# Vector-engine ordering in the token-shift stage of the fused attention and channel-mix kernel

A Trainium2 kernel in raw Bass for eight cores, reviewed for correctness before it was run.

## The reference

~~~python
import numpy as np
import jax
import jax.numpy as jnp
def _softmax(x, axis=-1):
    return jax.nn.softmax(x, axis=axis)
def _gelu(x):
    return jax.nn.gelu(x, approximate=True)
def _silu(x):
    return jax.nn.silu(x)
def _sigmoid(x):
    return jax.nn.sigmoid(x)
def _layernorm(x, axis=-1, eps=1e-5):
    m = jnp.mean(x, axis=axis, keepdims=True)
    v = jnp.var(x, axis=axis, keepdims=True)
    return (x - m) / jnp.sqrt(v + eps)
def _scatter_add(tgt, idx, src, axis=0):
    return tgt.at[idx].add(src)
def _segment_sum(src, seg, n):
    return jax.ops.segment_sum(src, seg, n)
kernel_name = 'mk_seq_postln_d1_jaxref_1024_7abbf6'
def setup_inputs(seed: int = 0):
    np.random.seed(seed)
    _w = jnp.asarray
    def _L0_attn_setup():
        import jax, jax.numpy as jnp
        import numpy as np
        D_MODEL = 1024
        N_HEADS = 16
        HEAD_DIM = D_MODEL // N_HEADS
        EPS = 1e-06
        def _split_heads(x):
            b, s, d = x.shape
            return x.reshape(b, s, N_HEADS, HEAD_DIM).transpose(0, 2, 1, 3)
        key = jax.random.key(seed)
        ks = jax.random.split(key, 10)
        s = 0.02
        return {'sequence': jax.random.normal(ks[0], (4, 2048, D_MODEL), dtype=jnp.float32), 'ln_gamma': jnp.ones((D_MODEL,), jnp.float32), 'ln_beta': jnp.zeros((D_MODEL,), jnp.float32), 'Wq': jax.random.normal(ks[1], (D_MODEL, D_MODEL), jnp.float32) * s, 'bq': jnp.zeros((D_MODEL,), jnp.float32), 'Wk': jax.random.normal(ks[2], (D_MODEL, D_MODEL), jnp.float32) * s, 'bk': jnp.zeros((D_MODEL,), jnp.float32), 'Wv': jax.random.normal(ks[3], (D_MODEL, D_MODEL), jnp.float32) * s, 'bv': jnp.zeros((D_MODEL,), jnp.float32), 'Wo': jax.random.normal(ks[4], (D_MODEL, D_MODEL), jnp.float32) * s, 'bo': jnp.zeros((D_MODEL,), jnp.float32), 'mu': jnp.zeros((1, 1, 1, 1), jnp.float32)}
    _L0_attn_in = _L0_attn_setup()
    def _L0_ffn_setup():
        import jax, jax.numpy as jnp
        import numpy as np
        DIM = 1024
        def _reference_tuple_inner(x, W_r, W_k, W_v, mu_r, mu_k):
            B, T, C = x.shape
            x_prev = jnp.concatenate([jnp.zeros((B, 1, C), x.dtype), x[:, :-1, :]], axis=1)
            xr = mu_r * x + (1.0 - mu_r) * x_prev
            xk = mu_k * x + (1.0 - mu_k) * x_prev
            r = jax.nn.sigmoid(jnp.einsum('btc,dc->btd', xr, W_r))
            k = jnp.einsum('btc,dc->btd', xk, W_k)
            k_act = jnp.square(jax.nn.relu(k))
            out = r * jnp.einsum('btc,dc->btd', k_act, W_v)
            new_state = x[:, -1, :]
            return (out, new_state)
        key = jax.random.key(seed)
        ks = jax.random.split(key, 6)
        B, T, C = (8, 2048, DIM)
        x = jax.random.normal(ks[0], (B, T, C), dtype=jnp.float32)
        s = 1.0 / np.sqrt(C)
        W_r = jax.random.uniform(ks[1], (C, C), jnp.float32, -s, s)
        W_k = jax.random.uniform(ks[2], (C, C), jnp.float32, -s, s)
        W_v = jax.random.uniform(ks[3], (C, C), jnp.float32, -s, s)
        mu_r = jax.random.uniform(ks[4], (C,), jnp.float32)
        mu_k = jax.random.uniform(ks[5], (C,), jnp.float32)
        return {'x': x, 'W_r': W_r, 'W_k': W_k, 'W_v': W_v, 'mu_r': mu_r, 'mu_k': mu_k}
    _L0_ffn_in = _L0_ffn_setup()
    _d = {
        "L0_attn_sequence": _L0_attn_in["sequence"],
        "L0_attn_ln_gamma": _L0_attn_in["ln_gamma"],
        "L0_attn_ln_beta": _L0_attn_in["ln_beta"],
        "L0_attn_Wq": _L0_attn_in["Wq"],
        "L0_attn_bq": _L0_attn_in["bq"],
        "L0_attn_Wk": _L0_attn_in["Wk"],
        "L0_attn_bk": _L0_attn_in["bk"],
        "L0_attn_Wv": _L0_attn_in["Wv"],
        "L0_attn_bv": _L0_attn_in["bv"],
        "L0_attn_Wo": _L0_attn_in["Wo"],
        "L0_attn_bo": _L0_attn_in["bo"],
        "L0_attn_mu": _L0_attn_in["mu"],
        "L0_ffn_W_r": _L0_ffn_in["W_r"],
        "L0_ffn_W_k": _L0_ffn_in["W_k"],
        "L0_ffn_W_v": _L0_ffn_in["W_v"],
        "L0_ffn_mu_r": _L0_ffn_in["mu_r"],
        "L0_ffn_mu_k": _L0_ffn_in["mu_k"],
    }
    _x0 = _d["L0_attn_sequence"]
    _d["L0_attn_sequence"] = jax.random.normal(jax.random.fold_in(jax.random.key(seed), 1), (2, 8192, 1024), dtype=_x0.dtype)
    del _x0
    return _d
def reference(L0_attn_sequence, L0_attn_ln_gamma, L0_attn_ln_beta, L0_attn_Wq, L0_attn_bq, L0_attn_Wk, L0_attn_bk, L0_attn_Wv, L0_attn_bv, L0_attn_Wo, L0_attn_bo, L0_attn_mu, L0_ffn_W_r, L0_ffn_W_k, L0_ffn_W_v, L0_ffn_mu_r, L0_ffn_mu_k):
    def _L0_attn_ref(sequence, ln_gamma, ln_beta, Wq, bq, Wk, bk, Wv, bv, Wo, bo, mu):
        import jax, jax.numpy as jnp
        import numpy as np
        D_MODEL = 1024
        N_HEADS = 16
        HEAD_DIM = D_MODEL // N_HEADS
        EPS = 1e-06
        def _split_heads(x):
            b, s, d = x.shape
            return x.reshape(b, s, N_HEADS, HEAD_DIM).transpose(0, 2, 1, 3)
        mean = jnp.mean(sequence, axis=-1, keepdims=True)
        var = jnp.mean(jnp.square(sequence - mean), axis=-1, keepdims=True)
        x = (sequence - mean) / jnp.sqrt(var + EPS) * ln_gamma + ln_beta
        q = _split_heads(x @ Wq.T + bq)
        k = _split_heads(x @ Wk.T + bk)
        v = _split_heads(x @ Wv.T + bv)
        scale = HEAD_DIM ** 0.5
        scores = jnp.einsum('bhqd,bhkd->bhqk', q, k) / scale
        scores = jax.nn.sigmoid(scores - mu) * jnp.exp(scores)
        scores = scores / jnp.sum(scores, axis=-1, keepdims=True)
        out = jnp.einsum('bhqk,bhkd->bhqd', scores, v)
        b, h, s, hd = out.shape
        out = out.transpose(0, 2, 1, 3).reshape(b, s, h * hd)
        return out @ Wo.T + bo
    def _L0_ffn_ref(x, W_r, W_k, W_v, mu_r, mu_k):
        import jax, jax.numpy as jnp
        import numpy as np
        DIM = 1024
        def _reference_tuple_inner(x, W_r, W_k, W_v, mu_r, mu_k):
            B, T, C = x.shape
            x_prev = jnp.concatenate([jnp.zeros((B, 1, C), x.dtype), x[:, :-1, :]], axis=1)
            xr = mu_r * x + (1.0 - mu_r) * x_prev
            xk = mu_k * x + (1.0 - mu_k) * x_prev
            r = jax.nn.sigmoid(jnp.einsum('btc,dc->btd', xr, W_r))
            k = jnp.einsum('btc,dc->btd', xk, W_k)
            k_act = jnp.square(jax.nn.relu(k))
            out = r * jnp.einsum('btc,dc->btd', k_act, W_v)
            new_state = x[:, -1, :]
            return (out, new_state)
        return _reference_tuple_inner(x, W_r, W_k, W_v, mu_r, mu_k)[0]
    x = L0_attn_sequence
    x = _layernorm(x + _L0_attn_ref(x, L0_attn_ln_gamma, L0_attn_ln_beta, L0_attn_Wq, L0_attn_bq, L0_attn_Wk, L0_attn_bk, L0_attn_Wv, L0_attn_bv, L0_attn_Wo, L0_attn_bo, L0_attn_mu), axis=-1)
    x = _layernorm(x + _L0_ffn_ref(x, L0_ffn_W_r, L0_ffn_W_k, L0_ffn_W_v, L0_ffn_mu_r, L0_ffn_mu_k), axis=-1)
    return x
~~~

## The kernel before

This version failed with a data race:

~~~text
RaceCondition: Single-core race (core 0)
WRITE(lastc) without proper synchronization with prior op READ(lastc) which is DVE instruction #2202, but this WRITE is only synchronized with DVE instructions through #2200.
Prior Instruction I-33005 : DVE TensorCopy out=[dt.float32@yt0_set:[[513, 128], [1, 1]]] in=[dt.float32@lastc_set:[[8, 128], [1, 1]]] 
Current Instruction I-33006 : DVE TensorCopy out=[dt.float32@lastc_set:[[8, 128], [1, 1]]] in=[dt.float32@bg1_set+511:[[512, 128], [1, 1]]] 
~~~

Parts that the change does not touch are left out, as marked.

~~~python
import numpy as np
from collections import deque
from contextlib import ExitStack
import concourse.bass as bass
import concourse.mybir as mybir
from concourse.bass_utils import run_bass_kernel_spmd
F32 = mybir.dt.float32
BF16 = mybir.dt.bfloat16
I32 = mybir.dt.int32
AX = mybir.AluOpType
AF = mybir.ActivationFunctionType
D = 1024
NB = 8
S = 8192
TOKQ = 2048
NG = S // 512
NC = TOKQ // 512
KS = S // 128
VW = 192
MAGIC = float(0x5F3759DF)
PAUSE = None
class Mark:
# ... lines 23 to 25 left out
class Line:
# ... lines 27 to 30 left out
    def wait(self, *toks):
        for tok in toks:
# ... lines 33 to 35 left out
            if v > self.met.get(m, 0):
                self.met[m] = v
                self.ops.append(lambda e, m=m, v=v: e.wait_ge(m.sem, v))
    def run(self, f):
        self.ops.append(f)
    def sig(self, f, mark=None, n=1):
# ... lines 42 to 44 left out
        return (m, m.v)
    def step(self, f):
        tok = self.sig(f)
        self.wait(tok)
# ... lines 49 to 70 left out
def act(out, in_, func, **kw):
    return lambda e: e.activation(out, in_, func, **kw)
def cp(out, in_):
    return lambda e: e.tensor_copy(out, in_)
def ts(out, in_, s1, s2, op0, op1=None):
# ... lines 76 to 82 left out
def build():
    nc = bass.Bass(target_bir_lowering=False, trn_type="TRN2")
    def ext_in(n, shape):
        return nc.dram_tensor(n, shape, F32, kind="ExternalInput").ap()
    def hbm(n, shape):
        return nc.dram_tensor(n, shape, BF16, kind="Internal").ap()
# ... lines 89 to 96 left out
    out_d = nc.dram_tensor("out", [TOKQ, D], F32, kind="ExternalOutput").ap()
# ... lines 98 to 101 left out
    with ExitStack() as big:
        E = big.enter_context
        def sb(stack, n, shape, dt=F32):
            return stack.enter_context(nc.sbuf_tensor(n, shape, dt))
        def marks(n, k):
            return [Mark(E(nc.semaphore(f"{n}{i}"))) for i in range(k)]
        PE, DVE, ACT, POOL, SP = (Line(m) for m in marks("eng", 5))
# ... lines 109 to 121 left out
        attx = sb(big, "attx", [128, NB], BF16)
        lastc = sb(big, "lastc", [128, NB])
        stat = sb(big, "stat", [128, 4, 2, 6])
        mv = sb(big, "mv", [128, 4, 2])
# ... lines 126 to 154 left out
        for idt in (idf, idb):
            POOL.step(lambda e, t=idt: e.memset(t[:], 0.0))
            tok_id = POOL.step(lambda e, t=idt: e.affine_select(
                out=t[:], in_=t[:], compare_op=AX.not_equal, fill=1.0, base=0,
                pattern=[[-1, 128]], channel_multiplier=1))
        DVE.run(lambda e: e.memset(oner[:], 1.0))
        DVE.run(lambda e: e.memset(onef[:], 1.0))
        DVE.run(lambda e: e.memset(qx[:], 0.0))
        DVE.wait(tok_const)
        tok_mub = DVE.sig(ts(mub[:], mu_sb[:], -0.5, None, AX.mult))
        def newton(k, eps, par, rows=128):
            r = slice(0, rows)
            DVE.step(ts(rv[r, 0:k], mv[r, 0:k, 1], eps, None, AX.add))
            DVE.step(ts(ry[r, 0:k].bitcast(I32), rv[r, 0:k].bitcast(I32),
                        -0.5, MAGIC, AX.mult, AX.add))
            DVE.step(ts(rh[r, 0:k], rv[r, 0:k], -0.5, None, AX.mult))
            yield
            for it in range(3):
                DVE.step(tt(rt[r, 0:k], ry[r, 0:k], ry[r, 0:k], AX.mult))
                DVE.step(tt(rt[r, 0:k], rt[r, 0:k], rh[r, 0:k], AX.mult))
                o = ry[r, 0:k] if it < 2 else rs[r, par, 0:k]
                DVE.step(stt(o, rt[r, 0:k], 1.5, ry[r, 0:k], AX.add, AX.mult))
                yield
            return DVE.step(stt(rn[r, par, 0:k], mv[r, 0:k, 0], -1.0, rs[r, par, 0:k],
                                AX.mult, AX.mult))
        st_k, st_v, st_q, st_x = {}, {}, {}, {}
# ... lines 181 to 211 left out
        def prep(q, ring):
            for w in ("wk", "wv", "wq"):
# ... lines 214 to 225 left out
                for i in range(2):
                    for c in range(NB):
                        f = mm(ring.banks[b][:, i:i + 1], wst[w][:, c, 128 * i:128 * (i + 1)],
                               col["bet"][:, c:c + 1], c == 0, c == NB - 1)
                        if c < NB - 1 or i == 0:
                            PE.run(f)
                        else:
                            tp = PE.sig(f)
# ... lines 234 to 241 left out
        def proj_rows(q, g, x, ring, w, i, bias, dst, book):
# ... lines 243 to 245 left out
            for c in range(NB):
                f = mm(ring.banks[b], wbf[q % 2][w][:, c, 128 * i:128 * (i + 1)],
                       xnt[x][:, c, :], c == 0, c == NB - 1)
                if c < NB - 1:
                    PE.run(f)
                else:
                    tok = PE.sig(f)
# ... lines 253 to 261 left out
        def proj_v(q, g, x, ring):
            e = nev[1] % 2
            nev[1] += 1
            for h in range(2):
                b = ring.take()
                PE.wait(ring.free[b], wok[(q, "wv")])
                for jj in range(2):
                    j = 2 * h + jj
                    for c in range(NB):
# ... lines 271 to 273 left out
                        if jj == 0 or c < NB - 1:
                            PE.run(f)
                        else:
                            tok = PE.sig(f)
# ... lines 278 to 281 left out
                src = ring.banks[b].rearrange("p (m t x) -> p m t x", m=4, t=2)
                ring.free[b] = DVE.sig(cp(dst, src))
                yield (0, 0.7)
            POOL.wait(ring.free[b])
# ... lines 286 to 291 left out
        def proj_x(q, x, ring):
            b = ring.take()
            PE.wait(ring.free[b])
            for i in range(2):
                for c in range(NB):
                    f = mm(ring.banks[b][:, i:i + 1], wbf[q % 2]["wq"][:, c, 128 * i:128 * (i + 1)],
                           xnt[x][:, c, 511:512], c == 0, c == NB - 1)
                    if i == 0 or c < NB - 1:
                        PE.run(f)
                    else:
                        tok = PE.sig(f)
# ... lines 303 to 324 left out
        NT = S // 128
        with ExitStack() as pro:
            xb = [sb(pro, f"xb{i}", [128, D]) for i in range(8)]
            xn = [sb(pro, f"xn{i}", [128, D], BF16) for i in range(4)]
            trp = [pro.enter_context(nc.psum_tensor(f"trp{i}", [128, 1024], BF16))
                   for i in range(2)]
            pring = Ring([pro.enter_context(nc.psum_tensor(f"pj{i}", [128, 512], F32))[:]
# ... lines 332 to 347 left out
            for s in range(NT + 14):
                if s < NT:
# ... lines 350 to 353 left out
                    DVE.wait(tok)
                    DVE.step(lambda e, s=s: e.bn_aggr(
                        mv[:, s % 4, :], stat[:, s % 4, :, :].rearrange("p a b -> p (a b)")))
                    if s % 4 == 3:
# ... lines 358 to 368 left out
                if 0 <= t < NT:
# ... lines 370 to 376 left out
                    for b2 in range(NB):
                        f = tr(trp[t % 2][:, 128 * b2:128 * (b2 + 1)],
                               xn[t % 4][:, 128 * b2:128 * (b2 + 1)], idb[:])
                        if b2 < NB - 1:
                            PE.run(f)
                        else:
                            x_tr[t] = PE.sig(f)
# ... lines 384 to 415 left out
        sc = [ps.enter_context(nc.psum_tensor(f"sc{i}", [128, 1024], F32)) for i in range(2)]
        op = [ps.enter_context(nc.psum_tensor(f"op{i}", [128, 512], F32)) for i in range(2)]
        ring = Ring([ps.enter_context(nc.psum_tensor(f"bg{i}", [128, 512], F32))[:]
# ... lines 419 to 441 left out
        def extra():
# ... lines 443 to 448 left out
            for p in range(NB):
# ... lines 450 to 453 left out
                for g in range(NG):
# ... lines 455 to 459 left out
                    for j in range(4):
# ... lines 461 to 463 left out
                        if j < 3:
                            PE.run(f)
                        else:
                            kx_rd[g % 2] = PE.sig(f)
                        yield (150, 0)
                yield PAUSE
                ACT.wait(kx_rd[1], tok_w)
                ACT.run(act(tx[:], ring.banks[b][:, 0:128], AF.Tanh, bias=mub[:], scale=0.0625))
                ring.free[b] = ACT.sig(act(ex[:], ring.banks[b][:, 0:128], AF.Exp, scale=0.125))
                yield PAUSE
# ... lines 474 to 478 left out
                for g in range(NG):
# ... lines 480 to 482 left out
                    for j in range(4):
# ... lines 484 to 486 left out
                        if j < 3:
                            PE.run(f)
                        else:
                            vx_rd[g % 2] = PE.sig(f)
                        yield (220, 0)
                DVE.wait(vx_rd[1])
                ring.free[b] = DVE.step(cp(sx[:], ring.banks[b][0:2, 0:VW]))
                DVE.step(lambda e: e.reciprocal(rx[:], sx[:, 64:65]))
                tok = DVE.sig(ts(sx[:], sx[:], rx[:], None, AX.mult))
                yield (0, 0.9)
                b = ring.take()
                PE.wait(ring.free[b], tok, tok_id)
                PE.run(mm(ring.banks[b][:, 0:1], sx[:, 0:128], idf[0:2, 0:1], True, True))
                tok = PE.sig(mm(ring.banks[b][:, 1:2], sx[:, 64:192], idf[0:2, 1:2], True, True))
                yield PAUSE
                DVE.wait(tok)
                DVE.run(cp(attx[0:64, p:p + 1], ring.banks[b][0:64, 0:1]))
                ring.free[b] = DVE.sig(cp(attx[64:128, p:p + 1], ring.banks[b][64:128, 1:2]))
                yield (0, 0.2)
        units = [(p, c) for p in range(NB) for c in (0, 1)]
        units += [(p, c) for c in (2, 3) for p in range(NB)]
        NU = len(units)
        NS = NU * KS
# ... lines 510 to 527 left out
        def scores(n):
# ... lines 529 to 532 left out
            for h in range(2):
# ... lines 534 to 536 left out
                if h == 0:
                    PE.run(f)
                else:
                    PE.sig(f, m1)
        def weights(n):
            ACT.wait((m1, n + 1))
            if n >= 4:
                ACT.wait((s1, n - 3))
            ACT.run(act(tb[n % 4][:], sc[n % 2][:], AF.Tanh, bias=mub[:], scale=0.0625))
            ACT.sig(act(eb[n % 4][:], sc[n % 2][:], AF.Exp, scale=0.125), a2)
        def product(n):
# ... lines 548 to 551 left out
        def values(n):
# ... lines 553 to 556 left out
            for h in range(2):
                f = mm(op[h][:], vb[G % 4][:, VW * j + 64 * h:VW * j + 64 * h + 128],
                       wb[n % 4][:, 512 * h:512 * (h + 1)], k == 0, k == KS - 1)
                if h == 0:
                    PE.run(f)
                else:
                    PE.sig(f, m2)
        def take_sums(u):
            DVE.wait((m2, (u + 1) * KS))
            DVE.run(cp(s0[:], op[0][:]))
            o_ok[0] = DVE.step(cp(s1b[:], op[1][:]))
        def epilogue(u):
            p, c = units[u]
            DVE.run(cp(dn[0:64, :], s0[64:128, :]))
            DVE.step(cp(dn[64:128, :], s1b[0:64, :]))
            yield (0, 1.1)
            for i in range(4):
# ... lines 574 to 577 left out
            DVE.wait(tok, att_rd.get(c - 3))
            DVE.run(tt(a[0:64, p, :], s0[0:64, :], dn[0:64, :], AX.mult))
            att_ok[(c, p)] = DVE.sig(tt(a[64:128, p, :], s1b[64:128, :], dn[64:128, :], AX.mult))
            yield (0, 1.2)
# ... lines 582 to 586 left out
            except StopIteration:
                q.popleft()
                return (0, 0)
            return r
        def behind(pe_max, dve_max):
            debt[0] = max(0.0, debt[0] - pe_max)
            debt[1] = max(0.0, debt[1] - dve_max)
            while epis and debt[1] < dve_max:
                r = advance(epis)
                debt[1] += r[1]
            while jobs and debt[0] < pe_max and debt[1] < dve_max:
                r = advance(jobs)
                if r is PAUSE:
                    break
                debt[0] += r[0]
                debt[1] += r[1]
        def until(key, book):
            while key not in book:
                advance(jobs)
        def slot(n):
            if (n + 10) % 4 == 0 and 0 <= (n + 10) // 4 < NU * NG:
                G = (n + 10) // 4
                if G % NG == 0:
                    until((units[G // NG][0], NG - 1), st_v)
                load_k(G)
            if (n + 8) % 4 == 0 and 0 <= (n + 8) // 4 < NU * NG:
                load_v((n + 8) // 4)
            if (n + 12) % KS == 0 and 0 <= (n + 12) // KS < NU:
                load_q((n + 12) // KS)
            if 0 <= n < NS:
                weights(n)
            if n >= 1:
                values(n - 1)
                if n % KS == 0:
                    take_sums(n // KS - 1)
                    epis.append(epilogue(n // KS - 1))
            if 0 <= n < NS:
                product(n)
                behind(1250, 0.75)
            if 0 <= n + 2 < NS:
                scores(n + 2)
        HALF = 16 * KS
        jobs.append(passes())
        jobs.append(extra())
        for n in range(-12, HALF):
            slot(n)
        while jobs:
            advance(jobs)
        first_end = [(PE.mark, PE.mark.v), (DVE.mark, DVE.mark.v), (ACT.mark, ACT.mark.v)]
        first_end += [(m, m.v) for m in dKE + dVE + dXS + dXN + dKX + dVX + list(dW.values())]
        flush()
        first.close()
        wf = {w: sb(ps, "w_" + w, [128, NB, D], BF16) for w in ("wo", "wr", "wkf", "wvf")}
        y = [sb(ps, f"y{i}", [128, D]) for i in range(4)]
        xr = [sb(ps, f"xr{i}", [128, D]) for i in range(2)]
        yt = [sb(ps, f"yt{i}", [128, 513]) for i in range(2)]
        df = sb(ps, "df", [128, 512])
        xrt = sb(ps, "xrt", [128, NB, 512], BF16)
        xkt = sb(ps, "xkt", [128, NB, 512], BF16)
        th = [sb(ps, f"th{i}", [128, D], BF16) for i in range(4)]
        ka = sb(ps, "ka", [128, NB, 512], BF16)
        tm = [sb(ps, f"tm{i}", [128, 512]) for i in range(2)]
        boe = sb(ps, "boe", [1, D], BF16)
        dF = {w: m for w, m in zip(wf, marks("df", 4))}
        dR, dO = marks("dr", 2), marks("do", 4)
        wf_ok = {}
        y_st = [None] * 4
        par = [0]
        def load_wf():
            POOL.wait(*first_end)
            SP.wait(*first_end)
            DVE.wait(*first_end)
            ACT.wait(*first_end)
            for w in wf:
                for c in range(NB):
                    wf_ok[w] = POOL.dma(dF[w], wf[w][:, c, :], wf_d[w][:, D * c:D * (c + 1)])
        def run_newton(k, eps, rows=128):
            par[0] ^= 1
            it = newton(k, eps, par[0], rows)
            while True:
                try:
                    next(it)
                except StopIteration as stop:
                    return stop.value
                yield (0, 0.3)
        def prev_row():
            SP.dma(dR[0], xr[0][0:1, :], bo_d)
            ld = SP.dma(dR[0], xr[1][0:1, :], xkv_d[S - 1:S, :])
            PE.wait(wf_ok["wo"])
            for lhs, what in ((bve, 0), (attx, 1)):
                for h in range(2):
                    f = slice(512 * h, 512 * (h + 1))
                    b = ring.take()
                    PE.wait(ring.free[b])
                    for p in range(NB):
                        m = mm(ring.banks[b][0:1, :], lhs[:, p:p + 1], wf["wo"][:, p, f],
                               p == 0, p == NB - 1 and what == 0)
                        if p < NB - 1 or what:
                            PE.run(m)
                        else:
                            tok = PE.sig(m)
                        yield (512, 0)
                    if what:
                        PE.wait(bo_ok)
                        tok = PE.sig(mm(ring.banks[b][0:1, :], oner[0:1, 0:1], boe[0:1, f],
                                        False, True))
                    DVE.wait(tok, ld)
                    if what == 0:
                        bo_ok = DVE.sig(tt(boe[0:1, f], ring.banks[b][0:1, :], xr[0][0:1, f], AX.add))
                        ring.free[b] = bo_ok
                    else:
                        ring.free[b] = DVE.step(tt(y[0][0:1, f], ring.banks[b][0:1, :],
                                                   xr[1][0:1, f], AX.add))
                        DVE.step(lambda e, h=h, f=f: e.bn_stats(stat[0:1, 0, h, :], y[0][0:1, f]))
                    yield (0, 1.2)
            DVE.step(lambda e: e.bn_aggr(mv[0:1, 0, :],
                                         stat[0:1, 0, :, :].rearrange("p a b -> p (a b)")))
            yield from run_newton(1, 1e-5, 1)
            DVE.step(ts(y[0][0:1, :], y[0][0:1, :], rs[0:1, par[0], 0:1], rn[0:1, par[0], 0:1],
                        AX.mult, AX.add))
            tok = DVE.step(ts(y[0][0:1, :], y[0][0:1, :], msk[0:1, :], None, AX.mult))
            yield (0, 2.0)
            b = ring.take()
            PE.wait(ring.free[b], tok)
            for c in range(NB):
                f = mm(ring.banks[b][:, c:c + 1], y[0][0:1, 128 * c:128 * (c + 1)], onef[0:1, 0:1],
                       True, True)
                if c < NB - 1:
                    PE.run(f)
                else:
                    tok = PE.sig(f)
            yield PAUSE
            DVE.wait(tok)
            ring.free[b] = DVE.sig(cp(lastc[:], ring.banks[b][:, 0:NB]))
        def norm_tiles(eps, outs, toks):
            yield from run_newton(4, eps)
            for i in range(4):
                for h in range(2):
                    f = slice(512 * h, 512 * (h + 1))
                    toks[i] = DVE.sig(ts(outs[i][:, f], y[i][:, f], rs[:, par[0], i:i + 1],
                                         rn[:, par[0], i:i + 1], AX.mult, AX.add))
                    yield (0, 0.4)
        def stats_of(i, h, tok):
            f = slice(512 * h, 512 * (h + 1))
            DVE.wait(tok)
            tok = DVE.sig(lambda e: e.bn_stats(stat[:, i, h, :], y[i][:, f]))
            if h == 1:
                DVE.wait(tok)
                DVE.step(lambda e: e.bn_aggr(mv[:, i, :],
                                             stat[:, i, :, :].rearrange("p a b -> p (a b)")))
        def ffn(c, t0):
            a = att[c % 3]
            x_ld = {}
            xr_rd = [None, None]
            def load_r(i):
                SP.wait(xr_rd[i % 2])
                r0 = 512 * c + 128 * i
                x_ld[i] = SP.dma(dR[i % 2], xr[i % 2][:], xkv_d[r0:r0 + 128, :])
            SP.wait(t0)
            load_r(0)
            load_r(1)
            for p in range(NB):
                while (c, p) not in att_ok:
                    yield PAUSE
            PE.wait(att_ok[(c, NB - 1)])
            for i in range(4):
                for h in range(2):
                    f = slice(512 * h, 512 * (h + 1))
                    b = ring.take()
                    PE.wait(ring.free[b])
                    for p in range(NB):
                        PE.run(mm(ring.banks[b], a[:, p, 128 * i:128 * (i + 1)],
                                  wf["wo"][:, p, f], p == 0, False))
                        yield (512, 0)
                    tok = PE.sig(mm(ring.banks[b], oner[0:1, 0:128], boe[0:1, f], False, True))
                    DVE.wait(tok, x_ld[i], y_st[i])
                    ring.free[b] = DVE.sig(tt(y[i][:, f], ring.banks[b], xr[i % 2][:, f], AX.add))
                    stats_of(i, h, ring.free[b])
                    yield (0, 1.4)
                xr_rd[i % 2] = ring.free[b]
                if i + 2 < 4:
                    load_r(i + 2)
            att_rd[c] = tok
            toks = {}
            yield from norm_tiles(1e-5, y, toks)
            PE.wait(toks[3])
            tok_mix = None
            for d in range(NB):
                b = ring.take()
                PE.wait(ring.free[b])
                for i in range(4):
                    f = tr(ring.banks[b][:, 128 * i:128 * (i + 1)], y[i][:, 128 * d:128 * (d + 1)],
                           idf[:])
                    if i < 3:
                        PE.run(f)
                    else:
                        tok = PE.sig(f)
                    yield (600, 0)
                v = yt[d % 2]
                DVE.wait(tok)
                DVE.run(cp(v[:, 0:1], lastc[:, d:d + 1]))
                DVE.run(cp(lastc[:, d:d + 1], ring.banks[b][:, 511:512]))
                ring.free[b] = DVE.step(cp(v[:, 1:513], ring.banks[b]))
                yield (0, 0.9)
                DVE.step(tt(df[:], v[:, 1:513], v[:, 0:512], AX.subtract))
                yield (0, 0.6)
                DVE.run(stt(xrt[:, d, :], df[:], col["mur"][:, d:d + 1], v[:, 0:512],
                            AX.mult, AX.add))
                tok_mix = DVE.sig(stt(xkt[:, d, :], df[:], col["muk"][:, d:d + 1], v[:, 0:512],
                                      AX.mult, AX.add))
                yield (0, 1.2)
            PE.wait(tok_mix)
            PE.wait(wf_ok["wkf"], wf_ok["wr"], wf_ok["wvf"])
            for d in range(NB):
                b = ring.take()
                PE.wait(ring.free[b])
                for p in range(NB):
                    f = mm(ring.banks[b], wf["wkf"][:, p, 128 * d:128 * (d + 1)], xkt[:, p, :],
                           p == 0, p == NB - 1)
                    if p < NB - 1:
                        PE.run(f)
                    else:
                        tok = PE.sig(f)
                    yield (512, 0)
                DVE.wait(tok)
                DVE.step(ts(tm[d % 2][:], ring.banks[b], 0.0, None, AX.max))
                yield (0, 0.7)
                ring.free[b] = DVE.sig(stt(ka[:, d, :], tm[d % 2][:], 0.5, ring.banks[b],
                                           AX.mult, AX.mult))
                yield (0, 0.7)
            tok_ka = ring.free[b]
            th_ok = {}
            for i in range(4):
                for h in range(2):
                    f = slice(512 * h, 512 * (h + 1))
                    b = ring.take()
                    PE.wait(ring.free[b])
                    for p in range(NB):
                        m = mm(ring.banks[b], xrt[:, p, 128 * i:128 * (i + 1)], wf["wr"][:, p, f],
                               p == 0, p == NB - 1)
                        if p < NB - 1:
                            PE.run(m)
                        else:
                            tok = PE.sig(m)
                        yield (512, 0)
                    yield PAUSE
                    ACT.wait(tok)
                    th_ok[i] = ACT.sig(act(th[i][:, f], ring.banks[b], AF.Tanh, scale=0.5))
                    ring.free[b] = th_ok[i]
            PE.wait(tok_ka)
            for i in range(4):
                for h in range(2):
                    f = slice(512 * h, 512 * (h + 1))
                    b = ring.take()
                    PE.wait(ring.free[b])
                    for p in range(NB):
                        m = mm(ring.banks[b], ka[:, p, 128 * i:128 * (i + 1)], wf["wvf"][:, p, f],
                               p == 0, p == NB - 1)
                        if p < NB - 1:
                            PE.run(m)
                        else:
                            tok = PE.sig(m)
                        yield (512, 0)
                    DVE.wait(tok, th_ok[i])
                    ring.free[b] = DVE.step(stt(tm[h][:], th[i][:, f], 1.0, ring.banks[b],
                                                AX.add, AX.mult))
                    yield (0, 0.7)
                    tok = DVE.sig(tt(y[i][:, f], tm[h][:], y[i][:, f], AX.add))
                    stats_of(i, h, tok)
                    yield (0, 1.3)
            yield from norm_tiles(1e-5, y, toks)
            for i in range(4):
                POOL.wait(toks[i])
                r0 = 512 * c + 128 * i
                y_st[i] = POOL.dma(dO[i], out_d[r0:r0 + 128, :], y[i][:])
            return
        def second():
            load_wf()
            yield PAUSE
            yield from prev_row()
            for c in range(NC):
                yield from ffn(c, (DVE.mark, DVE.mark.v))
        jobs.append(second())
        for n in range(HALF, NS + 1):
            slot(n)
        while epis:
            advance(epis)
        ring.banks += [sc[i][:, 512 * h:512 * (h + 1)] for i in range(2) for h in range(2)]
        ring.free += [(a2, a2.v)] * 4
        ring.banks += [op[0][:], op[1][:]]
        ring.free += [o_ok[0]] * 2
        while jobs:
            advance(jobs)
        POOL.wait(*[(m, m.v) for m in dO])
        flush()
        ps.close()
    return nc
_CACHE = {}
def kernel(L0_attn_sequence, L0_attn_ln_gamma, L0_attn_ln_beta,
           L0_attn_Wq, L0_attn_bq, L0_attn_Wk, L0_attn_bk,
           L0_attn_Wv, L0_attn_bv, L0_attn_Wo, L0_attn_bo, L0_attn_mu,
           L0_ffn_W_r, L0_ffn_W_k, L0_ffn_W_v, L0_ffn_mu_r, L0_ffn_mu_k):
    x = np.ascontiguousarray(np.asarray(L0_attn_sequence, dtype=np.float32))
    B = x.shape[0]
    NCORE = 8
    if "nc" not in _CACHE:
        _CACHE["nc"] = build()
    nc = _CACHE["nc"]
    def f32(a):
        return np.asarray(a, dtype=np.float32)
    def col8(a):
        return np.ascontiguousarray(f32(a).reshape(NB, 128).T)
    def slices(w):
        return np.ascontiguousarray(
            f32(w).T.reshape(NB, 128, 4, 256).transpose(2, 1, 0, 3)).reshape(4, 128, NB * 256)
    def rows(w):
        return np.ascontiguousarray(
            f32(w).T.reshape(NB, 128, D).transpose(1, 0, 2)).reshape(128, NB * D)
    shared = {"wq": slices(L0_attn_Wq), "wk": slices(L0_attn_Wk), "wv": slices(L0_attn_Wv),
              "wo": rows(L0_attn_Wo), "wr": rows(L0_ffn_W_r), "wkf": rows(L0_ffn_W_k),
              "wvf": rows(L0_ffn_W_v),
              "gam": col8(L0_attn_ln_gamma), "bet": col8(L0_attn_ln_beta),
              "mur": col8(L0_ffn_mu_r), "muk": col8(L0_ffn_mu_k),
              "bq": col8(L0_attn_bq), "bk": col8(L0_attn_bk), "bv": col8(L0_attn_bv),
              "bo": np.ascontiguousarray(f32(L0_attn_bo)).reshape(1, D),
              "mu": np.full((128, 1), float(f32(L0_attn_mu).reshape(())), dtype=np.float32)}
    per = NCORE // B
    in_maps = []
    for c in range(NCORE):
        b, t0 = c // per, TOKQ * (c % per)
        xkv = np.ascontiguousarray(np.concatenate([x[b, t0:], x[b, :t0]], axis=0))
        m = dict(shared)
        m.update({"xkv": xkv,
                  "msk": np.full((128, 1), 0.0 if t0 == 0 else 1.0, dtype=np.float32)})
        in_maps.append(m)
    res = run_bass_kernel_spmd(nc, in_maps, core_ids=list(range(NCORE)))
    out = np.empty(x.shape, dtype=np.float32)
    for c in range(NCORE):
        b, t0 = c // per, TOKQ * (c % per)
        out[b, t0:t0 + TOKQ] = res.results[c]["out"]
    return out
~~~

## The change

The token-shift stage transposes each 512-token chunk, puts the last token of the previous chunk in front of it, and saves its own last token in `lastc` for the next chunk. The change makes the Vector engine signal and wait on its own semaphore in that sequence, so that the old column of `lastc` has been read before the new one overwrites it. This should clear the reported race at the cost of one extra self-wait per 128-channel block. The rest of the kernel stays as it was.

~~~diff
--- before.py
+++ after.py
@@ -783,9 +783,9 @@
                         tok = PE.sig(f)
                     yield (600, 0)
                 v = yt[d % 2]
                 DVE.wait(tok)
-                DVE.run(cp(v[:, 0:1], lastc[:, d:d + 1]))
+                DVE.step(cp(v[:, 0:1], lastc[:, d:d + 1]))
                 DVE.run(cp(lastc[:, d:d + 1], ring.banks[b][:, 511:512]))
                 ring.free[b] = DVE.step(cp(v[:, 1:513], ring.banks[b]))
                 yield (0, 0.9)
                 DVE.step(tt(df[:], v[:, 1:513], v[:, 0:512], AX.subtract))
~~~

## The check

The check is the build for the chip, then a run in the instruction-level simulator with its race detector on. The run must end, and the outputs must be finite and agree with the reference within bounds. The ways it can end:

A. it passes
B. a data race: two accesses to the same memory (SBUF, PSUM or DRAM) that nothing orders, a PSUM bank conflict among them
C. a semaphore race: a wait that different increments can meet, or an increment or clear that is not ordered with a wait and can change what the wait sees
D. deadlock or hang: instructions wait on each other for ever, whether the build finds the cycle, the simulator stops, or the run times out
E. NaN or inf turns up in an output or on the way
F. wrong values: finite, but they differ from the reference by more than the check allows
G. a read of memory that was never written or still holds another tile's data, or an access out of bounds
H. the build refuses the kernel: no space, an operand or instruction that the hardware rules do not allow, or a check of the builder such as low-precision accumulation
I. the chip stops the program with an error

## The review, before the run

**The changed lines.** `DVE.step` is `sig` followed by `wait` on the same token. The write `cp(lastc[:, d:d + 1], ring.banks[b][:, 511:512])` therefore starts only after the read into `v[:, 0:1]` has completed, which is the pair the detector reported. The `lastc` write is still a bare `DVE.run`. The next line, `ring.free[b] = DVE.step(cp(v[:, 1:513], ...))`, signals later in the same queue and covers it. The tool message counts synchronisation as a prefix ("through #2200"), so this cover is enough. `take_sums` uses the same run-then-step pattern and had already executed many times. The VectorE skill page says that program order alone does not make a same-engine read after write safe, so every other Vector pair needs the same test.

**Token shift, d = 0..7.**
- `yt[d % 2]` is rewritten two trips later. The steps of trip d+1 cover the two `stt` reads of trip d.
- `df` is rewritten at d+1, after two steps that cover its readers.
- `lastc` column d is read in chunk c+1, long after the covering step in chunk c.
- Both PSUM reads precede the `ring.free[b]` token, so PE cannot reuse the bank early.

**Code after the reported failure, which is the least proven.**
- `tm[d % 2]`: the `ka` read at d is covered by the `tm` step at d+1. In the last loop, `stats_of` does `DVE.wait(tok)` on the add that reads `tm[h]` before the next i.
- `ka`, `xrt`, `xkt`: PE reads them. DVE waits for the last `wvf` matmul of chunk c, which follows all those reads in PE order, before it rewrites them in c+1.
- `th[i]`: ACT rewrites it in c+1 after a PE token. PE had waited on `tok_mix` of c+1, a DVE token later than the DVE reads in c.
- `y[i]`: the in-place add follows DVE's waits on the transposes. The store waits on `toks[i]`, and the next chunk's write waits on `y_st[i]`.
- `xr`: two buffers. Reload waits on `xr_rd` inside a chunk and on `t0` between chunks.
- `stat`, `mv`, `rs`, `rn`: each aggregate and each Newton operation is a step.
- `att[c % 3]`: chunk 3 reuses `att[0]` and waits on `att_rd.get(0)`. That entry is set when the first output projection is emitted. The projection costs 64 matmuls of 512, about 27 slots at 1250 per slot, after `prev_row`. The first chunk-3 epilogue comes 576 slots into the half, so the lookup does not return None.

**PSUM.** `sc` (2 × 2 banks), `op` (2) and `bg` (2) fill all eight banks. At the end, the four `sc` halves join the ring behind `(a2, a2.v)` and the two `op` banks behind `o_ok[0]`. Both tokens are final by then, because `slot(NS)` emits the last `take_sums`.

**Semaphores and deadlock.** Each visible wait names an increment emitted earlier in Python order, so emission order is a valid execution order. The extra step adds one increment per trip, 32 over four chunks, and tokens are read from the running count. Each `dO[i]` and, inside `ffn`, each `dR[i]` has one DMA in flight. `dF[w]` is waited on at its full total.

**Values.** x_prev + mu·(x − x_prev) matches the reference mix. (tanh(z/2)+1)·(0.5·relu(k)²·Wv) equals sigmoid(z)·relu(k)²·Wv. Both outer norms use 1e-5. The rotated rows put token t0−1 at `S - 1`, masked when t0 = 0. bf16 operands with fp32 accumulation should suffice.

**Least trust.** The later chunks (c = 1 to 3) and the final ring extension deserve the least trust, because the earlier run stopped at c = 0, d = 0. Parts of `Ring`, `product` and `epilogue` are hidden. The first half exercised them without a report. The build accepted the same instructions before, with no operand changed.

Chances: A 0.77, B 0.09, C 0.01, D 0.03, E 0.01, F 0.06, G 0.01, H 0.01, I 0.01.

Forecast: A

## The result

The version passed the check. It also gave the right result on a Trainium2 chip.

## Why

**The reported pair.** The earlier run stopped on a read of `lastc` (DVE #2202) followed by a write of `lastc` that was synchronised only through #2200. The report gives `lastc_set` with no column offset and `yt0_set` as the destination, so the pair is the d = 0 trip.

The read is now `DVE.step(cp(v[:, 0:1], lastc[:, d:d + 1]))`. `step` does `tok = self.sig(f)` and then `self.wait(tok)`. The overwrite that follows cannot start before the read has signalled completion.

Two near misses would have left the race. `DVE.sig` on the read would have raised the count without any wait. A `step` on the overwrite alone would have waited after the damage, not before it.

**The overwrite itself.** `DVE.run(cp(lastc[:, d:d + 1], ...))` still has no signal of its own. The next line, `ring.free[b] = DVE.step(cp(v[:, 1:513], ring.banks[b]))`, signals later in the same queue, and the report counts synchronisation as a prefix ("through #2200"). That step covers the write before chunk c+1 reads the column. It also covers both PSUM reads before the bank returns to the ring.

**The first value in `lastc`.** `prev_row` ends with `ring.free[b] = DVE.sig(cp(lastc[:], ring.banks[b][:, 0:NB]))`, which is a signal with no wait. Chunk 0 reads `lastc` only after its output projection. There `stats_of(i, h, ring.free[b])` makes DVE wait on later DVE tokens, and these cover the copy. The old report fits this, since it names the read against the later write and not `prev_row`'s write against the read.

**`yt` and `df`.** The two `stt` reads of trip d carry one signal and no wait. The steps of trip d+1 come after them in the queue, so `df` at d+1 and `yt[d % 2]` at d+2 are rewritten safely. Within this loop, the steps in between provide this. If all of them became `sig`, the same class of race could appear here (not run).

**Between chunks.** `xr_rd` starts again as `[None, None]` in each `ffn`, so in the printed code `t0` orders the first loads of `xr` in each chunk. It is taken as `(DVE.mark, DVE.mark.v)` when `second` reaches that call, after the previous chunk has been emitted. Taken once at the start of `second`, it would have been too low for every chunk, since `prev_row` reads `xr` as well. `y[i]` is protected by `DVE.wait(tok, x_ld[i], y_st[i])` against the store still reading it.

**`att[c % 3]`.** Chunk 3 reuses the buffer of chunk 0 through `att_rd.get(c - 3)`. The entry must exist when that epilogue is emitted, because a missing key yields no wait. The first chunk-3 epilogue is nine units of 64 slots into the second half. Chunk 0's projection is 64 matmuls charged 512 each against 1250 per slot, about 27 slots after `prev_row` by that charge alone, far below 576, so the key is there.

**PSUM at the end.** The extra ring banks carry `(a2, a2.v)` and `o_ok[0]`, both taken after the last slot, so `PE.wait(ring.free[b])` holds PE off such a bank until attention's last reads of it are done.

**What is not settled.** The earlier run shows the fault and this run shows it gone. No run leaves out any of the other orderings, so their necessity is argued from the code only (not run). The reported pair is a write after a read. The Trainium skill's page "VectorE: DVE Perf Modes" measures stale data for a read after a write, so whether the old order would have given wrong values on the chip is open (not run).

## On a chip

A simulator pass leaves open whether real engine timing exposes an ordering that the model does not. The stated chip result was right, which answers this for that run. Nothing shown speaks to other inputs or repeated runs.

## The review in hindsight

The forecast was right. The step that decided it: "`DVE.step` is `sig` followed by `wait` on the same token", so the write "starts only after the read into `v[:, 0:1]` has completed, which is the pair the detector reported". It then asked whether the still bare write was covered, and used the prefix wording of the report to close that.

One real gap concerns the changed buffer itself. The review says "`lastc` column d is read in chunk c+1, long after the covering step in chunk c". That says nothing about chunk 0, where the writer is `prev_row`'s `DVE.sig(cp(lastc[:], ...))`, with no wait of its own. The ordering exists through the DVE waits in `stats_of`, but the review never named it.

It also moved from the skill's read-after-write measurement to "every other Vector pair" without noting that the reported pair, a write after a read, is not the hazard that the page measured. The forecast did not depend on either point.

## What to carry to other kernels

When a detector reports a same-engine race, check that the fix places, between the two named accesses, a wait that covers the first or an explicit drain, since a signal alone or a wait after the second one does not order them. Then list every writer and reader of that buffer, including the one that sets its first value, and find the wait that covers each. A race stops the run at its first report, so code after that point is unproven and has to be traced afresh, especially buffers reused across later trips.
